# A change to a kernel

A Trainium2 kernel in raw Bass. Each change is traced through the code before it is run; then its result is given, and at the end why.

## The inputs

From the reference program:

~~~python
kernel_name = 'mk_flamingo_gated_d4_seqx_r4_c07a69'
~~~

The reference program's inputs, by name, type and shape:

~~~text
x: float32 [32, 112, 256]
ctx_1024: float32 [32, 375, 256]
mask_BxS2_bk0: bool [32, 375]
mask_BxSxS2_fk0: float32 [32, 112, 375]
mask_BxS2_bf1: bool [32, 375]
mask_BxSxS2_ik1: int32 [32, 112, 375]
g_xattn: float32 [4]
g_ffn: float32 [4]
L0_xattn_Wq: float32 [256, 256]
L0_xattn_bq: float32 [256]
L0_xattn_Wk: float32 [256, 256]
L0_xattn_bk: float32 [256]
L0_xattn_Wo: float32 [256, 256]
L0_xattn_bo: float32 [256]
L0_ffn_Wr: float32 [256, 8]
L0_ffn_norm_w: float32 [8, 256]
L0_ffn_Wg: float32 [8, 256, 512]
L0_ffn_Wu: float32 [8, 256, 512]
L0_ffn_Wd: float32 [8, 512, 256]
L0_ffn_f_norm: float32 [256]
L0_ffn_fWg: float32 [256, 128]
L0_ffn_fWu: float32 [256, 128]
L0_ffn_fWd: float32 [128, 256]
L1_ffn_ew: float32 [6, 3]
L1_ffn_act_w: float32 [6]
L1_ffn_We: float32 [20, 256, 256]
L1_ffn_be: float32 [20, 256]
L1_ffn_Wq: float32 [6, 256, 256]
L1_ffn_Wk: float32 [6, 256, 256]
L1_ffn_Wv: float32 [6, 256, 256]
L1_ffn_Wo: float32 [6, 256, 256]
L1_ffn_ln_g: float32 [256]
L1_ffn_ln_b: float32 [256]
L2_xattn_Wq: float32 [256, 256]
L2_xattn_bq: float32 [256]
L2_xattn_Wk: float32 [256, 256]
L2_xattn_bk: float32 [256]
L2_xattn_Wv: float32 [256, 256]
L2_xattn_bv: float32 [256]
L2_xattn_Wo: float32 [256, 256]
L2_xattn_bo: float32 [256]
L2_ffn_ternary_weight: int32 [256, 256]
L2_ffn_bias: float32 [256]
L2_ffn_act_scale: float32 []
L3_xattn_gamma: float32 [256]
L3_xattn_beta: float32 [256]
L3_ffn_router_w: float32 [8, 256]
L3_ffn_router_b: float32 [8]
L3_ffn_expert_weights: float32 [8, 256, 256]
~~~

## The kernel

This version passes the check below. Parts that the changes do not touch are left out, as marked.

~~~python
import concourse.bass as bass
from concourse import mybir
from itertools import count as counter
F32 = mybir.dt.float32
U32 = mybir.dt.uint32
I32 = mybir.dt.int32
U8 = mybir.dt.uint8
ALU = mybir.AluOpType
ACT = mybir.ActivationFunctionType
AX = mybir.AxisListType
B, S, D, L = 32, 112, 256, 375
P = 128
# ... lines 13 to 16 left out
ITERS = B // NB
# ... lines 18 to 23 left out
def sem(nc, name):
    return nc.alloc_semaphore(f"{name}_{next(SERIAL)}")
# ... lines 26 to 717 left out
E, F, F4, TOP_K, CAPACITY = 8, 512, 128, 2, 1024
FC = F // P
G = NB
GH = 2
HS = G // GH * S
ROWS = E * CAPACITY
TILES = 4
UR = TILES * P
RMS_EPS = 1e-6
DROPPED = 65536.0
def mixture_weights(k, w):
    nc = k.nc
    w.fwg = sb(nc, "fwg", [P, DC, F4], F32)
    w.fwu = sb(nc, "fwu", [P, DC, F4], F32)
    w.fwd = sb(nc, "fwd", [P, D], F32)
    w.f_norm = sb(nc, "f_norm", [P, DC], F32)
    w.wr = sb(nc, "wr", [P, DC, E], F32)
    w.norm = sb(nc, "norm", [P, E, DC], F32)
    w.iota_i = sb(nc, "iota_i", [S, E], I32)
    w.base_i = sb(nc, "base_i", [S, E], I32)
    w.iota = sb(nc, "iota", [S, E], F32)
    w.base = sb(nc, "base", [S, E], F32)
    w.counts = sb(nc, "counts", [S, E], F32)
    w.stats = sb(nc, "stats", [S, B, 6], F32)
    w.mean_var = sb(nc, "mean_var", [S, B, 2], F32)
    w.var_eps = sb(nc, "var_eps", [S, B], F32)
    w.rstd = sb(nc, "rstd", [S, B], F32)
    w.both_eps = sb(nc, "both_eps", [S, B], F32)
    w.r_inv = sb(nc, "r_inv", [S, B], F32)
    w.root = sb(nc, "root", [S, B], F32)
    w.xr_scale = sb(nc, "xr_scale", [S, B], F32)
    names = "shared_loaded norms_loaded iota_ready tables_done gate_scaled up_scaled stats_done mean_done scale_step xr_scales_done r_invs_done"
    w.s = {n: sem(nc, n) for n in names.split()}
def token_scales(k, w, pool, g, part):
    s = w.s
    cut = slice(g * G, (g + 1) * G)
    half, neg_half = k.half[0:S, 0:G], k.neg_half[0:S, 0:G]
    if part == 0:
        pool.wait_ge(s["mean_done"], (g + 1) * G)
        pool.tensor_scalar(w.both_eps[:, cut], w.mean_var[:, cut, 1], 1.0 + RMS_EPS, LN_EPS * RMS_EPS, ALU.mult, ALU.add).then_inc(s["scale_step"], 1)
        pool.wait_ge(s["scale_step"], 4 * g + 1)
        pool.tensor_tensor(w.xr_scale[:, cut], w.both_eps[:, cut], neg_half, ALU.pow).then_inc(s["xr_scales_done"], 1)
    elif part == 1:
        pool.tensor_tensor(w.root[:, cut], w.both_eps[:, cut], half, ALU.pow).then_inc(s["scale_step"], 1)
        pool.tensor_scalar(w.var_eps[:, cut], w.mean_var[:, cut, 1], LN_EPS, None, ALU.add).then_inc(s["scale_step"], 1)
    else:
        pool.wait_ge(s["scale_step"], 4 * g + 3)
        pool.tensor_tensor(w.rstd[:, cut], w.var_eps[:, cut], neg_half, ALU.pow).then_inc(s["scale_step"], 1)
        pool.wait_ge(s["scale_step"], 4 * g + 4)
        pool.tensor_tensor(w.r_inv[:, cut], w.root[:, cut], w.rstd[:, cut], ALU.mult).then_inc(s["r_invs_done"], 1)
def route_tokens(k, w):
    nc = k.nc
    GROUPS = B // G
    HJ = G // GH
    with nc.cleanup_on_exit():
        xr = sb(nc, "xr", [S, 2, G, D], F32)
        xr_t = sb(nc, "xr_t", [P, 2, DC, G * S], F32)
        logits = sb(nc, "logits", [S, G, E], F32)
        top = sb(nc, "top", [S, G], F32)
        exps = sb(nc, "exps", [S, G, E], F32)
        total = sb(nc, "total", [S, G], F32)
        probs = sb(nc, "probs", [S, G, E], F32)
        best = sb(nc, "best", [S, G, 8], F32)
        best_at = sb(nc, "best_at", [S, G, 8], U32)
        best_f = sb(nc, "best_f", [S, G, 8], F32)
        route = sb(nc, "route", [S, TOP_K, G, E], F32)
        routes = sb(nc, "routes", [S, G, E], F32)
        group_count = sb(nc, "group_count", [S, E], F32)
        place = sb(nc, "place", [S, G, E], F32)
        late = sb(nc, "late", [S, G, E], F32)
        picked = sb(nc, "picked", [S, 2, TOP_K, G, E], F32)
        row_late = sb(nc, "row_late", [S, 2, TOP_K, G], F32)
        put_f = sb(nc, "put_f", [S, TOP_K, G], F32)
        put_at = sb(nc, "put_at", [S, 2, TOP_K, G], U32)
        over = sb(nc, "over", [S, G], F32)
        kept = sb(nc, "kept", [S, G], F32)
        shared_coef = sb(nc, "shared_coef", [S, G], F32)
        coef_sum = sb(nc, "coef_sum", [S, G], F32)
        self_gain = sb(nc, "self_gain", [S, G], F32)
        gated = sb(nc, "gated", [P, GH, HS], F32)
        hidden = sb(nc, "hidden", [P, GH, HS], F32)
        XT, GATE, UP, LOGITS, PLACES, DOWN = 0, 2, 3, 4, 5, 6
        names = ("normed transposed xt_copied logits_done logits_read exps_done best_found routes_done places_done places_read dve_step put_ready "
                 "gate_done gated_done up_done hidden_done down_done self_added added")
        s = {n: sem(nc, n) for n in names.split()}
        scattered = [sem(nc, f"scattered{g}") for g in range(GROUPS)]
        with nc.Block() as block:
            @block.sync
            def _(sp):
                for e in range(E):
                    sp.dma_start(w.wg[:, e, :, :], k.inputs["L0_ffn_Wg"][e].rearrange("(c p) f -> p c f", p=P)).then_inc(w.expert_loaded[e], 16)
                    sp.dma_start(w.wu[:, e, :, :], k.inputs["L0_ffn_Wu"][e].rearrange("(c p) f -> p c f", p=P)).then_inc(w.expert_loaded[e], 16)
                    sp.dma_start(w.wd[:, e, :, :], k.inputs["L0_ffn_Wd"][e].rearrange("(c p) d -> p c d", p=P)).then_inc(w.expert_loaded[e], 16)
            @block.gpsimd
            def _(pool):
                for part in range(3):
                    token_scales(k, w, pool, GROUPS - 1, part)
                pool.wait_ge(k.queue_zeroed, k.zero_dmas * 16)
                for g in range(GROUPS):
# ... lines 817 to 822 stand in the diff
                    pool.wait_ge(scattered[g], 16 * G * TOP_K)
            @block.vector
            def _(dve):
                step = [0]
                def link(ins):
                    step[0] += 1
                    ins.then_inc(s["dve_step"], 1)
                    dve.wait_ge(s["dve_step"], step[0])
                def each(col, width):
                    return col.unsqueeze(2).broadcast_to([S, G, width])
                def normalise(g):
                    dve.wait_ge(w.s["xr_scales_done"], g + 1)
                    if g >= 2:
                        dve.wait_ge(scattered[g - 2], 16 * G * TOP_K)
                        dve.wait_ge(s["transposed"], 4 * (g - 1))
                        dve.wait_ge(s["self_added"], G * (g - 1))
                    for j in range(G):
                        x = g * G + j
                        dve.tensor_scalar(xr[:, g % 2, j, :], k.x_sb[:, x, :], w.mean_var[:, x, 0:1], w.xr_scale[:, x:x + 1],
                                          ALU.subtract, ALU.mult).then_inc(s["normed"], 1)
                def shift_logits(g):
                    cut = slice(g * G, (g + 1) * G)
                    dve.wait_ge(s["logits_done"], g + 1)
                    dve.wait_ge(w.s["r_invs_done"], g + 1)
                    link(dve.tensor_tensor(logits[:, :, :], k.ps[0:S, LOGITS, 0:G * E].rearrange("p (g e) -> p g e", g=G),
                                           each(w.r_inv[:, cut], E), ALU.mult))
                    link(dve.tensor_reduce(top[:, :], logits[:, :, :], AX.X, ALU.max))
                    dve.tensor_tensor(logits[:, :, :], logits[:, :, :], each(top[:, :], E), ALU.subtract).then_inc(s["logits_read"], 1)
                def pick(g):
                    dve.wait_ge(s["exps_done"], g + 1)
                    link(dve.tensor_reduce(total[:, :], exps[:, :, :], AX.X, ALU.add))
                    link(dve.reciprocal(total[:, :], total[:, :]))
                    link(dve.tensor_tensor(probs[:, :, :], exps[:, :, :], each(total[:, :], E), ALU.mult))
                    for j in range(G):
                        ins = dve.max(best[:, j, :], probs[:, j, :])
                    link(ins)
                    for j in range(G):
                        ins = dve.max_index(best_at[:, j, :], best[:, j, :], probs[:, j, :])
                    link(ins)
                    link(dve.tensor_copy(best_f[:, :, :], best_at[:, :, :]))
                    for r in range(TOP_K):
                        ins = dve.tensor_tensor(route[:, r, :, :], w.iota[:, :].unsqueeze(1).broadcast_to([S, G, E]), each(best_f[:, :, r], E), ALU.is_equal)
                    link(ins)
                    dve.tensor_tensor(routes[:, :, :], route[:, 0, :, :], route[:, 1, :, :], ALU.add).then_inc(s["routes_done"], 1)
                    dve.wait_ge(s["routes_done"], g + 1)
                    dve.tensor_reduce(group_count[:, :], routes[:, :, :].rearrange("p g e -> p e g"), AX.X, ALU.add)
                def hide(g, h):
                    n = GH * g + h
                    dve.wait_ge(s["gated_done"], n + 1)
                    dve.wait_ge(s["up_done"], n + 1)
                    dve.tensor_tensor(hidden[:, h, :], gated[:, h, :], k.ps[:, UP, 0:HS], ALU.mult).then_inc(s["hidden_done"], 1)
                def find_rows(g):
                    dve.wait_ge(s["places_done"], g + 1)
                    place_ps = k.ps[0:S, PLACES, 0:G * E].rearrange("p (g e) -> p g e", g=G)
                    dve.tensor_scalar(late[:, :, :], place_ps, float(CAPACITY), None, ALU.is_ge)
                    ins = dve.scalar_tensor_tensor(place[:, :, :], place_ps, float(CAPACITY - 1), w.base[:, :].unsqueeze(1).broadcast_to([S, G, E]),
                                                   ALU.min, ALU.add)
                    link(ins)
                    dve.tensor_tensor(w.counts[:, :], w.counts[:, :], group_count[:, :], ALU.add).then_inc(s["places_read"], 1)
                    for i, t in enumerate((place, late)):
                        for r in range(TOP_K):
                            ins = dve.tensor_tensor(picked[:, i, r, :, :], route[:, r, :, :], t[:, :, :], ALU.mult)
                    link(ins)
                    link(dve.tensor_reduce(row_late[:, :, :, :], picked[:, :, :, :, :], AX.X, ALU.add))
                    link(dve.scalar_tensor_tensor(put_f[:, :, :], row_late[:, 1, :, :], DROPPED, row_late[:, 0, :, :], ALU.mult, ALU.add))
                    if g >= 2:
                        dve.wait_ge(scattered[g - 2], 16 * G * TOP_K)
                    dve.tensor_copy(put_at[:, g % 2, :, :], put_f[:, :, :]).then_inc(s["put_ready"], 1)
                def set_gains(g):
                    cut = slice(g * G, (g + 1) * G)
                    tg = k.tg[0:S, 4:5]
                    for r in range(TOP_K):
                        dve.tensor_copy(w.fetch_at[:, r, cut], row_late[:, 0, r, :])
                    link(dve.tensor_tensor(over[:, :], row_late[:, 1, 0, :], row_late[:, 1, 1, :], ALU.max))
                    dve.tensor_scalar(shared_coef[:, :], over[:, :], tg, None, ALU.mult)
                    link(dve.tensor_scalar(kept[:, :], over[:, :], -1.0, 1.0, ALU.mult, ALU.add))
                    link(dve.tensor_scalar(kept[:, :], kept[:, :], tg, None, ALU.mult))
                    for r in range(TOP_K):
                        ins = dve.tensor_tensor(w.coef[:, r, cut], best[:, :, r], kept[:, :], ALU.mult)
                    link(ins)
                    link(dve.tensor_tensor(coef_sum[:, :], w.coef[:, 0, cut], w.coef[:, 1, cut], ALU.add))
                    link(dve.tensor_scalar(coef_sum[:, :], coef_sum[:, :], tg, None, ALU.add))
                    link(dve.tensor_tensor(self_gain[:, :], coef_sum[:, :], w.r_inv[:, cut], ALU.mult))
                def add_self(g):
                    for j in range(G):
                        x = k.x_sb[:, g * G + j, :]
                        dve.scalar_tensor_tensor(x, xr[:, g % 2, j, :], self_gain[:, j:j + 1], x, ALU.mult, ALU.add).then_inc(s["self_added"], 1)
                def add_shared(g):
                    for j in range(G):
                        x = k.x_sb[:, g * G + j, :]
                        pair, u = divmod(g * G + j, 2)
                        if u == 0:
                            dve.wait_ge(s["down_done"], pair + 1)
                        dve.wait_ge(s["self_added"], g * G + j + 1)
                        dve.scalar_tensor_tensor(x, k.ps[0:S, DOWN + pair % 2, u * D:(u + 1) * D], shared_coef[:, j:j + 1], x,
                                                 ALU.mult, ALU.add).then_inc(s["added"], 1)
                normalise(0)
                for g in range(GROUPS):
                    shift_logits(g)
                    hide(g, 0)
                    pick(g)
                    hide(g, 1)
                    find_rows(g)
                    if g + 1 < GROUPS:
                        normalise(g + 1)
                    set_gains(g)
                    add_self(g)
                    add_shared(g)
            @block.scalar
            def _(act):
                def copy(n):
                    g, q = divmod(n, 4)
                    h, c = divmod(q, DC)
                    act.wait_ge(s["transposed"], n + 1)
                    if g >= 2:
                        act.wait_ge(s["up_done"], GH * (g - 1))
                    act.activation(xr_t[:, g % 2, c, h * HS:(h + 1) * HS], k.ps[:, XT + n % 2, 0:HS], ACT.Copy).then_inc(s["xt_copied"], 1)
                def gelu(n):
                    act.wait_ge(s["gate_done"], n + 1)
                    if n >= 2:
                        act.wait_ge(s["hidden_done"], n - 1)
                    act.activation(gated[:, n % GH, :], k.ps[:, GATE, 0:HS], ACT.Gelu).then_inc(s["gated_done"], 1)
                for n in range(4):
                    copy(n)
                for g in range(GROUPS):
                    act.wait_ge(s["logits_read"], g + 1)
                    act.activation(exps[:, :, :], logits[:, :, :], ACT.Exp).then_inc(s["exps_done"], 1)
                    for h in range(GH):
                        gelu(GH * g + h)
                    if g + 1 < GROUPS:
                        for q in range(4):
                            copy(4 * (g + 1) + q)
            @block.tensor
            def _(pe):
                def transpose(g):
                    for q in range(4):
                        h, c = divmod(q, DC)
                        n = 4 * g + q
                        if n >= 2:
                            pe.wait_ge(s["xt_copied"], n - 1)
                        for i in range(HJ):
                            if c == 0:
                                pe.wait_ge(s["normed"], G * g + h * HJ + i + 1)
                            mm = pe.transpose(k.ps[:, XT + n % 2, i * S:(i + 1) * S], xr[:, g % 2, h * HJ + i, c * P:(c + 1) * P], k.ident[0:S, 0:S])
                        mm.then_inc(s["transposed"], 1)
                def route_rows(g):
                    pe.wait_ge(s["xt_copied"], 4 * (g + 1))
                    if g:
                        pe.wait_ge(s["logits_read"], g)
                    for j in range(G):
# ... lines 973 to 1008 left out
                for g in range(GROUPS):
# ... lines 1010 to 1012 left out
                    if g + 1 < GROUPS:
                        transpose(g + 1)
                    down(g)
                    if g + 1 < GROUPS:
# ... lines 1017 to 1125 left out
def add_outputs(k, w):
    nc = k.nc
    with nc.cleanup_on_exit():
        fetch = sb(nc, "fetch", [S, TOP_K, G], U32)
        coef = sb(nc, "coef", [S, TOP_K, G], F32)
        fetched = sb(nc, "fetched", [S, TOP_K, G, D], F32)
        with nc.Fori(0, B // G) as it, nc.cleanup_on_exit():
# ... lines 1133 to 1135 left out
            with nc.Block() as block:
                @block.vector
                def _(dve):
# ... lines 1139 to 1141 left out
                    for j in range(G):
                        x = batch(k.x_sb, first + j)
                        dve.wait_ge(in_sb[j], 16 * TOP_K)
                        for r in range(TOP_K):
                            if r:
                                dve.wait_ge(s["added"], TOP_K * j + r)
                            dve.scalar_tensor_tensor(x, fetched[:, r, j, :], coef[:, r, j:j + 1], x, ALU.mult, ALU.add).then_inc(s["added"], 1)
                @block.gpsimd
                def _(pool):
                    pool.wait_ge(s["fetch_ready"], 1)
                    for j in range(G):
                        for r in range(TOP_K):
                            pool.indirect_dma_start(fetched[:, r, j, :], None, k.outputs[:, :],
                                                    bass.IndirectOffsetOnAxis(ap=fetch[:, r, j:j + 1], axis=0)).then_inc(in_sb[j], 16)
def mixture_of_experts(k, w):
    nc = k.nc
    with nc.cleanup_on_exit():
# ... lines 1159 to 1161 left out
        w.fetch_at = sb(nc, "fetch_at", [S, TOP_K, B], U32)
        w.coef = sb(nc, "coef", [S, TOP_K, B], F32)
# ... lines 1164 to 1171 left out
STREAMS = NB // PAIR
# ... lines 1173 to 1202 left out
        be = sb(nc, "be", [EDGES, D], F32)
# ... lines 1204 to 1303 left out
def searched_network(k):
    nc = k.nc
    edges = searched_edges()
    with nc.cleanup_on_exit():
# ... lines 1308 to 1340 left out
        GROUPS = ITERS * STREAMS
# ... lines 1342 to 1354 left out
        stats_at = {last_item(g - STREAMS) - 3: g for g in range(STREAMS, GROUPS)}
        input_at = {last_item(g - STREAMS) - 1: g for g in range(STREAMS, GROUPS)}
        final_at = {last_item(g) + 5: g for g in range(GROUPS)}
# ... lines 1358 to 2355 left out
def build(nc, k):
    k.nc = nc
    with nc.cleanup_on_exit(), nc.allow_non_contiguous_dma(reason="bias vectors as columns"):
# ... lines 2359 to 2367 left out
        k.queue = nc.dram_tensor("queue", (ROWS, D), F32).ap()
        k.outputs = nc.dram_tensor("outputs", (ROWS, D), F32).ap()
        k.zeros = sb(nc, "zeros", [P, 2 * D], F32)
        k.zero_dmas = ROWS // (2 * P)
# ... lines 2372 to 2419 left out
~~~

## The check

Each version is built for the chip and then run in the instruction-level simulator with its race detector on. The run must end, and the outputs must be finite and agree with the reference within bounds. A version can fail by a data race, a semaphore race, a deadlock, NaN or inf, wrong values, a read of memory that it has not written, or a refusal by the build. The simulator fills memory that was never written with NaN and refuses most reads of bytes that still belong to an earlier tile.

## Change 1, to the kernel above

~~~diff
--- before.py
+++ after.py
@@ -817,6 +817,8 @@
                     pool.wait_ge(s["put_ready"], g + 1)
                     for j in range(G):
                         for r in range(TOP_K):
+                            if TOP_K * j + r >= 2:
+                                pool.wait_ge(scattered[g], 16 * (TOP_K * j + r - 1))
                             pool.indirect_dma_start(k.queue[:, :], bass.IndirectOffsetOnAxis(ap=put_at[:, g % 2, r, j:j + 1], axis=0), xr[:, g % 2, j, :], None,
                                                     bounds_check=ROWS - 1, oob_is_err=False).then_inc(scattered[g], 16)
                 for g in range(GROUPS):
~~~

### Trace

1. The diff has one hunk, in the Pool block of `route_tokens`. Inside the scatter loop it adds `if TOP_K * j + r >= 2: pool.wait_ge(scattered[g], 16 * (TOP_K * j + r - 1))` ahead of each indirect DMA. It touches the semaphore `scattered[g]` and nothing else: no buffer, bank, shape, index or allocation changes.

2. Indices first. `TOP_K` is 2, so n = `TOP_K * j + r` counts DMAs in group g in issue order: j=0 gives n=0,1; j=1 gives n=2,3; the last is n = 2G-1. `G = NB` has its value on an omitted line. `HS = G // GH * S` must fit the 512 fp32 columns of a bank and the loops pair batches, so G is at least 2 and n=2 and n=3 exist. The new wait therefore executes in every group.

3. Could a wait hang? Before DMA n is issued, DMAs 0..n-1 have been issued, each with `.then_inc(scattered[g], 16)`. The greatest value reachable is 16n. The wait asks 16(n-1). For n=2: reachable 32, asked 16. For n=3: reachable 48, asked 32. For n=2G-1: reachable 16(2G-1), asked 16(2G-2). Each target is supplied by DMAs issued earlier on the same queue, with no dependence on a later instruction. The Vector engine waits on `scattered[g - 2]`, for a group whose waits end two groups earlier. No cycle is formed.

4. Is the threshold tied to particular DMAs? At n=2, DMA 0 and DMA 1 have both been issued with nothing between them: n=0 and n=1 carry no wait. Both add to `scattered[g]`. The wait for 16 can be met by the 16 of DMA 0, by the 16 of DMA 1, or by a mixture such as 9 from one and 7 from the other. The Trainium skill's DMA page states that each of the 16 engines posts its own +1 as it finishes, and that with two DMAs in flight on one semaphore a wait at an intermediate multiple can pass before the earlier one has fully landed. Issue order on the Pool queue does not help: the same page says completion is not ordered between DMAs.

5. At n=3, the wait asks 32 while 48 may be pending. The preceding wait (16) did not establish that DMA 0 finished; it established only that 16 of the 32 pending increments had arrived. So DMAs 0, 1 and 2 may all still hold outstanding increments, and several combinations reach 32. The last trip is of the same form: one whole DMA's worth of slack stays in the count. Every added wait is thus ambiguous about which increments satisfy it.

6. Do the existing waits have this form? The closing one is `pool.wait_ge(scattered[g], 16 * G * TOP_K)`, reached after all 2G DMAs of that group: 2G times 16 is exactly the total, so only the full set meets it. `normalise` and `find_rows` wait for the same total. In `add_outputs`, `in_sb[j]` is awaited at `16 * TOP_K`, again the total for that semaphore. `scattered` is also a list with one semaphore per group. The new waits are the only partial-count waits on this semaphore in the printed code.

7. Does the ambiguity corrupt data? Each DMA reads `put_at[:, g % 2, ...]` and `xr[:, g % 2, j, :]` and writes distinct rows of `k.queue`. Reuse of `put_at` and `xr` is guarded by the full-count waits for group g-2, which remain. Nothing consumes a particular DMA's completion after the partial wait; it acts as throttling only. So no new data race, wrong value or stale read comes from it.

8. Is the instruction legal for Pool? `pool.wait_ge` on a semaphore is used in the same block already, and 16(2G-2) is below the total already awaited. The build has nothing to refuse here.

9. Weighing: hang, data race, bounds and space all close. The remaining fault is the wait at 16 with 32 pending, which either of two unordered DMAs, or a mixture, can meet. That matches a semaphore race directly, and it is present in group 0 at n=2 on every schedule, since nothing orders DMA 0's completion before DMA 1's. The forecast is that the race detector reports it there; the residual doubt is whether it treats one Pool queue's DMA increments as ordered.

Verdict before the run: it fails with a semaphore race (chance of passing: 13 in 100).

### Result

The version failed with a semaphore race.

~~~text
SemaphoreRace: Pool (I-3142) waits for semaphore $158 scattered0_194 >= 16, which can be met by Pool (I-3136) (incremented it to 16) and also by Pool (I-3139) (incremented it to 32): on hardware the wait may pass after either.
~~~

## Trying a fix

Steps 4 and 5 found it: `scattered0_194 >= 16` is the n=2 wait of group 0, and I-3136 and I-3139 are DMAs 0 and 1. A repair must await every increment already issued. Waiting only at `r == 0` does so and leaves at most `TOP_K` DMAs pending.

~~~diff
--- before.py
+++ after.py
@@ -818,6 +818,6 @@
                     for j in range(G):
                         for r in range(TOP_K):
-                            if TOP_K * j + r >= 2:
-                                pool.wait_ge(scattered[g], 16 * (TOP_K * j + r - 1))
+                            if j and r == 0:
+                                pool.wait_ge(scattered[g], 16 * TOP_K * j)
                             pool.indirect_dma_start(k.queue[:, :], bass.IndirectOffsetOnAxis(ap=put_at[:, g % 2, r, j:j + 1], axis=0), xr[:, g % 2, j, :], None,
                                                     bounds_check=ROWS - 1, oob_is_err=False).then_inc(scattered[g], 16)
~~~

Before batch j, exactly `TOP_K * j` DMAs have been issued on `scattered[g]`, so `16 * TOP_K * j` is their whole sum and only all of them meet it. Later increments are ordered after the wait. The targets need only DMAs already issued, so no deadlock arises, and the total-count waits stay unchanged. No semaphore or space is added. The bound of two in flight holds, by pairs instead of a rolling window. The small residual risk is a fault hidden behind the first. Chance of passing: 95 in 100.

The patched version passed the check.

The run confirms that the whole-sum waits cure the ambiguity; it was not run on a chip. They order more than needed: within a group each pair must drain before the next starts, so the overlap of DMA n with DMA n-1 across pairs is lost. "A repair must await every increment already issued" is too strong: separate semaphores would also do. "At most `TOP_K` DMAs pending" holds per group; across a group boundary four may be.

## Why change 1 failed

A count wait is refused when an increment it does not count can stand in for a counted one and is ordered neither after the wait nor after the counted ones. The DMA skill page leaves completions unordered. Before the change, printed waits on `scattered` took full totals.

On a chip the early wait would only loosen a throttle: `put_at` and `xr` are reused only behind `16 * G * TOP_K`. The printed code points to an objection of the checker alone; not run on a chip.

The trace in hindsight. The forecast was right. Step 4 decided it.

Step 2's conclusion, "G is at least 2 and n=2 and n=3 exist", is true, but the bank limit that it cites does not give it: a limit on `HS` bounds G from above. The lower bound comes from `HJ = G // GH` with `GH = 2`, since G = 1 would give `HS` = 0. The value of `NB` is on a left-out line; the message's wait at 16 confirms that n = 2 exists.

The result settles step 9's doubt whether DMA increments from one Pool queue count as ordered: they do not. Step 7's finding of no data damage was not tested.

To carry over. When a wait is added between DMAs that share a semaphore, compare its target with the total issued on that semaphore up to that point; a smaller target is safe only if the increments that it does not count are ordered after those that it counts, as when their DMAs were issued behind a wait for the full earlier count. Without that order, more than one DMA can meet it.
